# A change to a kernel

A Trainium2 kernel in raw Bass. Each change is traced through the code before it is run; then its result is given, and at the end why.

## The kernel

This version passes the check below. Parts that the changes do not touch are left out, as marked.

~~~python
from contextlib import ExitStack
import concourse.bass as bass
from concourse import mybir
F32 = mybir.dt.float32
I32 = mybir.dt.int32
ALU = mybir.AluOpType
ACT = mybir.ActivationFunctionType
AX = mybir.AxisListType
P = 128
TB = 68
GT = 4
BIG = 1e38
FAR = float(1 << 20)
def egat_kernel(nc, x, src, dst, edge_attr, W_ni, W_nj, W_fij, W_node, attn, bias, out):
    N, D = x.shape
    E = src.shape[0]
    L, H, _ = attn.shape
    HD = H * D
    C = D + 1
    HC = H * C
    K = C + 2 * D
    DST0, EF0 = C, C + D
    NB = -(-E // (P * TB))
    NB += NB % 2
    T = NB * TB
    NP = NB // 2
    NG = TB // GT
    FULL = E // T
    REST = E - FULL * T
    NQ = 125
    NCOL = N // NQ
    M = H + D
    assert NQ * NCOL == N and TB % GT == 0 and HD == P and FULL < P and E < P * T
    SLOPE = 0.2
    PAD = P * T - E
    PADR = 98
    assert PAD * D % PADR == 0 and PAD * D // PADR <= TB * HC
    nf_tab = nc.dram_tensor("nf_tab", (N, C), F32, kind="Internal").ap()
    ef_tab = nc.dram_tensor("ef_tab", (P * T, D), F32, kind="Internal").ap()
    edge_first = nc.dram_tensor("edge_first", (P * T, D), F32, kind="Internal").ap()
    u_tab = nc.dram_tensor("u_tab", (P * T, HC), F32, kind="Internal").ap()
    m_tab = nc.dram_tensor("m_tab", (P * T, H), F32, kind="Internal").ap()
    dst_tab = nc.dram_tensor("dst_tab", (P, T), F32, kind="Internal").ap()
    run_tab = nc.dram_tensor("run_tab", (N + 1, 1), F32, kind="Internal").ap()
    ef_blk = ef_tab.rearrange("(p t) d -> p (t d)", t=T)
    first_blk = edge_first.rearrange("(p t) d -> p (t d)", t=T)
    u_blk = u_tab.rearrange("(p t) c -> p (t c)", t=T)
    m_blk = m_tab.rearrange("(p t) h -> p (t h)", t=T)
    with ExitStack() as ctx:
        def sb(name, shape, dt=F32):
            return ctx.enter_context(nc.sbuf_tensor(name, shape, dt))
        def ps(name, shape):
            return ctx.enter_context(nc.psum_tensor(name, shape, F32))
        def sem(name):
            return ctx.enter_context(nc.semaphore(name))
        rows = [sb(f"rows{s}", [P, TB * K]) for s in range(2)]
        rows3 = [r[:, :].rearrange("p (t k) -> p t k", k=K) for r in rows]
        first_st = sb("first_st", [P, TB * D])
        ef_st = sb("ef_st", [P, TB * D])
        ef_new = [sb(f"ef_new{s}", [P, TB * D]) for s in range(2)]
        U = [sb(f"U{s}", [P, TB * HC]) for s in range(2)]
# ... lines 62 to 77 left out
        nf3 = nf[:, :].rearrange("q (b c) -> q b c", c=C)
        x_sb = sb("x_sb", [NQ, NCOL * D])
        w_edge = sb("w_edge", [K, HD])
        w_out = sb("w_out", [P, M])
# ... lines 82 to 85 left out
        has_edge = sb("has_edge", [NQ, NCOL])
        d1_idx = sb("d1_idx", [P, 1], I32)
        joined = sb("joined", [P, P])
        apart = sb("apart", [P, P])
        end_get = sb("end_get", [P, 1], I32)
# ... lines 91 to 95 left out
        m_in = sb("m_in", [P, H])
# ... lines 97 to 102 left out
        rden = sb("rden", [NQ, NCOL * H])
# ... lines 104 to 106 left out
        n_ps = ps("n_ps", [P, 2 * GT * P])
        z4 = U[0][0:NQ, 0:NCOL * HC].rearrange("q (b h c) -> q b h c", h=H, c=C)
        s4 = U[1][0:NQ, 0:NCOL * HD].rearrange("q (b h d) -> q b h d", h=H, d=D)
        dcol = U[0][:, 0:T + 1].bitcast(I32)
        dcolf = U[1][:, 0:T + 1]
        xmp = jw[:, 0:P].bitcast(I32)
        first_f, next_f, node_f, part_f = (rden[:, a * NCOL:(a + 1) * NCOL] for a in range(4))
        mean = m_spread[0:NQ, 0:NCOL]
        var = m_spread[0:NQ, NCOL:2 * NCOL]
        xc = ef_new[0][0:NQ, 0:NCOL * D].rearrange("q (b d) -> q b d", d=D)
        xsq = ef_new[1][0:NQ, 0:NCOL * D].rearrange("q (b d) -> q b d", d=D)
        x3 = x_sb[:, :].rearrange("q (b d) -> q b d", d=D)
        first3 = first_st[:, :].rearrange("p (t d) -> p t d", d=D)
        sc3 = [a[:, :].rearrange("p (t h) -> p t h", h=H) for a in sc]
        mx3 = [a[:, :].rearrange("p (t h) -> p t h", h=H) for a in mx]
        zeroed = sem("zeroed")
# ... lines 123 to 126 left out
        prep = sem("prep")
        lasts_t = sem("lasts_t")
        rooted = sem("rooted")
        dst_out = sem("dst_out")
        chunk_idx = sem("chunk_idx")
        chunk_in = [sem(f"chunk_in{s}") for s in range(2)]
        counted = sem("counted")
        run_out = sem("run_out")
        run_in = sem("run_in")
        run_end_in = sem("run_end_in")
        first_zero = sem("first_zero")
        nf_ready = sem("nf_ready")
        tab_out = sem("tab_out")
        w_in = sem("w_in")
# ... lines 141 to 156 left out
        ef_out = [sem(f"ef_out{s}") for s in range(2)]
# ... lines 158 to 162 left out
        u_out = [sem(f"u_out{s}") for s in range(2)]
        sliced = sem("sliced")
        normed = sem("normed")
# ... lines 166 to 171 left out
        u_in_ready = sem("u_in_ready")
        j_exp2 = sem("j_exp2")
        u_fixed = sem("u_fixed")
        z_in = sem("z_in")
        nd = sem("nd")
        s_turned = sem("s_turned")
        sT_ready = sem("sT_ready")
        n_ready = sem("n_ready")
        x_out = sem("x_out")
        passed = {e: sem(f"passed_{e}") for e in ("sp", "pool", "pe")}
        EFI = (16, 32)
        UI = (32, 16)
        DB = NQ
        AHEAD = 2
        HEAD = (NG + 1) // 2
        LEAKY_EVERY = 16
        def steps(i, span, last, turn, edges, scores):
            for jj in span:
                for stage, q in ((turn, jj + AHEAD), (edges, jj + 1), (scores, jj)):
                    for m in (2 * q, 2 * q + 1):
                        if m >= 0 and not (last and m >= 2 * NG):
                            stage(i + m // (2 * NG), m // NG % 2, m % NG)
        part_groups = [5, 4, 4, 2, NG - 15]
        part_of = [a for a, n in enumerate(part_groups) for _ in range(n)]
        groups = [range(g, min(g + GT, NCOL)) for g in range(0, NCOL, GT)]
        JS, NS = 11, 4
        WI = 16 * (4 + 2 * H)
        with nc.Block() as block:
            @block.sync
            def _(eng):
                eng.wait_ge(zeroed, 3)
                eng.dma_start(dcol[0:FULL, 1:T + 1],
                              dst[0:FULL * T].rearrange("(p t) -> p t", t=T)).then_inc(dst_in, 16)
                eng.dma_start(dcol[FULL:FULL + 1, 1:REST + 1],
                              dst[FULL * T:E].rearrange("(p t) -> p t", p=1)).then_inc(dst_in, 16)
# ... lines 207 to 209 left out
                eng.dma_start(src_sb[0:FULL, :],
                              src[0:FULL * T].rearrange("(p t) -> p t", t=T)).then_inc(src_in, 16)
                eng.dma_start(src_sb[FULL:FULL + 1, 0:REST],
                              src[FULL * T:E].rearrange("(p t) -> p t", p=1)).then_inc(src_in, 16)
                eng.dma_start(x_sb[:, :],
                              x.rearrange("(q b) d -> q (b d)", b=NCOL)).then_inc(x_in, 16)
                eng.wait_ge(prep, 1)
                eng.dma_start(dst_tab[:, :], U[1][:, 1:T + 1]).then_inc(dst_out, 16)
                eng.dma_start(ef_tab[0:FULL * T, :].rearrange("(p t) d -> p (t d)", t=T),
                              edge_attr[0:FULL * T, :].rearrange("(p t) d -> p (t d)", t=T)
                              ).then_inc(ef_out[0], 16)
                eng.dma_start(ef_tab[FULL * T:E, :], edge_attr[FULL * T:E, :]
                              ).then_inc(ef_out[1], 16)
                eng.wait_ge(prep, 12)
                eng.dma_start(run_tab[0:N, :].rearrange("(q b) o -> q (b o)", b=NCOL),
                              rden[:, 0:NCOL]).then_inc(run_out, 16)
                eng.dma_start(run_tab[N:N + 1, :], u_end[0:1, 0:1]).then_inc(run_out, 16)
                eng.wait_ge(run_out, 32)
                eng.dma_start(rden[:, NCOL:2 * NCOL],
                              run_tab[1:N + 1, :].rearrange("(q b) o -> q (b o)", b=NCOL)
                              ).then_inc(run_in, 16)
                eng.wait_ge(zeroed, 6)
                w = TB * HC
                eng.dma_start(first_blk[:, 0:w], U[0][:, :]).then_inc(u_out[0], 16)
                eng.dma_start(first_blk[:, w:2 * w], U[0][:, :]).then_inc(u_out[0], 16)
                eng.dma_start(first_blk[:, 2 * w:T * D], U[1][:, 0:T * D - 2 * w]
                              ).then_inc(u_out[1], 16)
                eng.dma_start(ef_tab[E:P * T, :].rearrange("a d -> (a d)")
                              .rearrange("(r w) -> r w", r=PADR),
                              U[1][0:PADR, 0:PAD * D // PADR]).then_inc(ef_out[1], 16)
                eng.wait_ge(u_out[0], UI[0])
                eng.wait_ge(u_out[1], UI[1])
                eng.wait_ge(ef_out[1], EFI[1])
                eng.sem_inc(first_zero, 1)
                with eng.Fori(0, L, 1) as l:
                    eng.wait_ge(w_used, l + 1)
                    eng.wait_ge(o_ready, l * (NB * NG) + 2)
                    eng.sem_inc(passed["sp"], 1)
                    lw = bass.ds(l, 1)
                    def one(ap):
                        return ap.rearrange("a b c -> (a b) c")
# ... lines 251 to 257 left out
                                      allow_slow_non_contiguous=True).then_inc(w_in, 16)
                        eng.dma_start(w_node[h * D:(h + 1) * D, :],
                                      one(W_node[lw, :, h * D:(h + 1) * D])).then_inc(w_in, 16)
                    eng.wait_ge(nf_ready, l + 1)
                    eng.dma_start(nf_tab.rearrange("(q b) c -> q (b c)", b=NCOL), nf[:, :]
                                  ).then_inc(tab_out, 16)
                    eng.wait_ge(ef_out[0], l * (16 * NP) + EFI[0])
                    eng.sem_inc(passed["sp"], 1)
                    eng.wait_ge(ef_out[1], l * (16 * NP) + EFI[1])
                    eng.wait_ge(first_out, l * (16 * NCOL) + 16 * NCOL)
                    eng.sem_inc(passed["sp"], 1)
                    def load(k, col):
                        eng.wait_ge(ef_spread, k)
                        eng.dma_start(ef_st[:, :], ef_blk[:, bass.ds(col, TB * D)]
                                      ).then_inc(ef_in, 16)
                        eng.wait_ge(dst_spread, k * D)
                        eng.dma_start(first_st[:, :], first_blk[:, bass.ds(col, TB * D)]
                                      ).then_inc(first_in, 16)
                    def store(k, b):
                        s = k[1]
                        eng.wait_ge(sums_done, k[0] * HC + (l + (HC + 1)))
                        eng.dma_start(u_blk[:, bass.ds(b * (TB * HC), TB * HC)], U[s][:, :]
                                      ).then_inc(u_out[s], 16)
                        eng.dma_start(m_blk[:, bass.ds(b * (TB * H), TB * H)], mx[s][:, H:]
                                      ).then_inc(u_out[s], 16)
                    load(l * NB + 1, 0)
                    load(l * NB + 2, TB * D)
                    with eng.Fori(0, NP - 1, 1) as i:
                        for s in range(2):
                            k = l * NB + i * 2 + s
                            load(k + 3, (i * 2 + (s + 2)) * (TB * D))
                            store((k, s), i * 2 + s)
                    for s in range(2):
                        store((l * NB + (NB - 2 + s), s), NB - 2 + s)
                eng.wait_ge(nf_ready, L + 2)
                eng.dma_start(out.rearrange("(q b) d -> q (b d)", b=NCOL), x_sb[:, :]
                              ).then_inc(x_out, 16)
                eng.wait_ge(x_out, 16)
                eng.wait_ge(ef_out[0], EFI[0] + 16 * NP * L)
                eng.wait_ge(ef_out[1], EFI[1] + 16 * NP * L)
            @block.gpsimd
            def _(eng):
# ... lines 300 to 303 left out
                eng.iota(end_get[:, :], pattern=[[0, 1]], base=0, channel_multiplier=T
                         ).then_inc(made, 1)
                eng.wait_ge(dst_out, 16)
                eng.wait_ge(chunk_idx, 1)
                for b in range(NCOL):
                    if b >= 2:
                        eng.wait_ge(counted, b - 1)
                    eng.indirect_dma_start(rows[b % 2][0:NQ, 0:T], None, dst_tab[:, :],
                                           bass.IndirectOffsetOnAxis(
                                               ap=last_idx[:, b:b + 1], axis=0)
                                           ).then_inc(chunk_in[b % 2], 16)
                eng.wait_ge(run_out, 32)
                eng.wait_ge(prep, 13)
                eng.indirect_dma_start(m_in[:, 0:1], None, run_tab[:, :],
                                       bass.IndirectOffsetOnAxis(ap=d1_idx[:, 0:1], axis=0)
                                       ).then_inc(run_end_in, 16)
                eng.wait_ge(prep, 30)
                eng.wait_ge(src_in, 32)
                eng.wait_ge(first_zero, 1)
                with eng.Fori(0, L, 1) as l:
                    eng.wait_ge(nf_ready, l + 1)
                    eng.sem_inc(passed["pool"], 1)
                    for b in range(NCOL):
                        eng.indirect_dma_start(edge_first[:, :],
                                               bass.IndirectOffsetOnAxis(
                                                   ap=first_idx[:, b:b + 1], axis=0),
                                               nf[:, b * C:b * C + D], None,
# ... lines 331 to 372 left out
                    for b in range(NCOL):
                        eng.indirect_dma_start(U[0][0:NQ, b * HC:(b + 1) * HC], None,
                                               u_tab[:, :],
                                               bass.IndirectOffsetOnAxis(
                                                   ap=last_idx[:, b:b + 1], axis=0)
                                               ).then_inc(z_in, 16)
            @block.tensor
            def _(eng):
                eng.wait_ge(prep, 3)
# ... lines 382 to 385 left out
                with eng.Fori(0, L, 1) as l:
# ... lines 387 to 403 left out
                    def edges(i, s, g):
                        n, y = (l * NB + i * 2 + s) * NG + g, (s * NG + g) % 2
                        eng.wait_ge(xT_ready, n + 3)
                        eng.wait_ge(lr_ready, n + 1)
                        eng.matmul(f_ps[y][:, :], w_edge[:, :], xT[y][0:K, :],
                                   start=True, stop=True).then_inc(f_ready, 1)
                    def scores(i, s, g):
                        n, y = (l * NB + i * 2 + s) * NG + g, (s * NG + g) % 2
                        eng.wait_ge(lr_ready, n + 3)
                        eng.wait_ge(sc_ready, n * 2 + 2)
                        for u in range(GT):
                            mm = eng.matmul(o_ps[y][:, u * M:(u + 1) * M],
                                            lr[y][:, u * P:(u + 1) * P], w_out[:, :],
                                            start=True, stop=True)
                        mm.then_inc(o_ready, 1)
# ... lines 419 to 431 left out
                    mm.then_inc(jw_turned, 1)
                    eng.wait_ge(j, l * JS + 5)
                    for h in range(H):
                        mm = eng.matmul(o_ps[0][:, h * C:(h + 1) * C],
                                        jwT[:, h * P:(h + 1) * P],
                                        U3[1][:, TB - 1, h * C:(h + 1) * C],
                                        start=True, stop=True)
                    mm.then_inc(u_in_ready, 1)
                    eng.wait_ge(nd, l * NS + 3)
                    def node_turn(n):
                        if n >= 2:
                            eng.wait_ge(sT_ready, l * len(groups) + (n - 1))
                        for u, b in enumerate(groups[n]):
                            mm = eng.transpose(xT_ps[n % 2][:, u * DB:(u + 1) * DB],
                                               U[1][0:NQ, b * HD:(b + 1) * HD],
                                               ident[0:NQ, 0:NQ])
                        mm.then_inc(s_turned, 1)
                    node_turn(0)
                    for n in range(len(groups)):
                        if n + 1 < len(groups):
                            node_turn(n + 1)
                        eng.wait_ge(sT_ready, l * len(groups) + (n + 1))
                        for u, b in enumerate(groups[n]):
                            mm = eng.matmul(n_ps[0:NQ, b * D:(b + 1) * D],
                                            xT[n % 2][:, u * DB:(u + 1) * DB], w_mean[:, :],
                                            start=True, stop=True)
                        mm.then_inc(n_ready, 1)
            @block.scalar
            def _(eng):
                eng.sem_inc(xT_ready, 2)
                eng.sem_inc(sc_ready, 4)
                eng.sem_inc(ef_spread, 1)
                eng.wait_ge(normed, 5)
                eng.activation(var, var, ACT.Sqrt).then_inc(rooted, 1)
                with eng.Fori(0, L, 1) as l:
                    def spread(k, s):
                        eng.wait_ge(ef_in, k * 16 + 16)
                        eng.wait_ge(turned, k * NG + NG)
                        eng.activation(rows3[s][:, :, EF0:K],
                                       ef_st[:, :].rearrange("p (t d) -> p t d", d=D),
                                       ACT.Copy).then_inc(ef_spread, 1)
                    def take_xT(i, s, g):
                        n, y = (l * NB + i * 2 + s) * NG + g, (s * NG + g) % 2
                        eng.wait_ge(turned, n + 2 * NG + 1)
                        eng.wait_ge(f_ready, n + 1)
                        eng.activation(xT[y][0:K, :], xT_ps[y][0:K, :], ACT.Copy
                                       ).then_inc(xT_ready, 1)
                    def weigh(k):
                        eng.wait_ge(expo_done, k * 3 + 3)
                        eng.activation(wts[:, :, :], expo[:, :, :], ACT.Exp).then_inc(wts_ready, 1)
                    def lower(i, s, g, first):
                        if s == 0 and g == 2 and not first:
                            weigh(l * NB + i * 2 - 1)
                        n, y = (l * NB + i * 2 + s) * NG + g, (s * NG + g) % 2
                        eng.wait_ge(f_ready, n + 3)
                        eng.wait_ge(lr_ready, n + 1)
                        eng.activation(f_low[y][:, :], f_ps[y][:, :], ACT.Copy, scale=SLOPE
                                       ).then_inc(f_low_ready, 1)
# ... lines 490 to 535 left out
            def _(eng):
                def wide(ap, shape):
                    return ap.broadcast_to(shape)
                eng.memset(dcol, N).then_inc(zeroed, 1)
                eng.memset(src_sb[:, :], 0).then_inc(zeroed, 1)
                eng.wait_ge(zeroed, 2)
                eng.memset(dcol[0:1, 0:1], -1).then_inc(zeroed, 1)
                eng.memset(u_end[:, :], float(E)).then_inc(zeroed, 1)
                eng.sem_inc(lr_ready, 2)
                eng.sem_inc(prod_done, 4)
                eng.sem_inc(dst_spread, D)
                eng.wait_ge(dst_in, 48)
                eng.tensor_copy(dcolf, dcol).then_inc(prep, 1)
                eng.wait_ge(made, 3)
                eng.tensor_scalar(ident[:, :], xmp, 0.0, None, ALU.is_equal).then_inc(prep, 1)
                eng.wait_ge(prep, 1)
                eng.tensor_copy(jwT[:, 0:P], wide(dcolf[:, T:T + 1], [P, P])).then_inc(prep, 1)
                eng.tensor_tensor(same[:, :], dcolf[:, 1:T + 1], dcolf[:, 0:T], ALU.is_equal
                                  ).then_inc(prep, 1)
# ... lines 555 to 569 left out
                eng.tensor_copy(last_idx[:, :], part_f).then_inc(chunk_idx, 1)
                eng.tensor_scalar(jwT[:, P:2 * P], xmp, 0.0, None, ALU.is_lt).then_inc(prep, 1)
                eng.wait_ge(prep, 9)
                eng.scalar_tensor_tensor(joined[:, :], f_ps[0][:, 0:P], dcolf[:, 1:2],
                                         jwT[:, P:2 * P], ALU.is_equal, ALU.mult
                                         ).then_inc(prep, 1)
                eng.wait_ge(prep, 10)
                eng.tensor_scalar(apart[:, :], joined[:, :], -1.0, BIG, ALU.add, ALU.mult
                                  ).then_inc(prep, 1)
                for b in range(NCOL):
                    eng.wait_ge(chunk_in[b % 2], 16 * (b // 2 + 1))
                    eng.tensor_scalar(U[0][0:NQ, (b % 2) * T:(b % 2 + 1) * T],
                                      rows[b % 2][0:NQ, 0:T], node_f[:, b:b + 1], None,
                                      ALU.is_lt, ALU.add, accum_out=first_f[:, b:b + 1]
                                      ).then_inc(counted, 1)
                eng.wait_ge(counted, NCOL)
                eng.scalar_tensor_tensor(first_f, part_f, float(T), first_f, ALU.mult, ALU.add
                                         ).then_inc(prep, 1)
                eng.tensor_scalar(d1_idx[:, :], dcolf[:, 1:2], 1.0, float(N), ALU.add, ALU.min
                                  ).then_inc(prep, 1)
                eng.wait_ge(dst_out, 16)
                eng.tensor_copy(m_in[:, 1:2], end_get[:, :]).then_inc(prep, 1)
                eng.tensor_scalar(m_in[:, 2:3], dcolf[:, 1:2], float(N - 1), None, ALU.min
                                  ).then_inc(prep, 1)
                eng.wait_ge(prep, 15)
                eng.memset(U[0][:, :], 0.0).then_inc(zeroed, 1)
                eng.memset(U[1][:, :], 0.0).then_inc(zeroed, 1)
                eng.wait_ge(x_in, 16)
                wide_q = [NQ, NCOL, D]
                eng.tensor_reduce(mean, x3, AX.X, ALU.add).then_inc(normed, 1)
                eng.wait_ge(normed, 1)
                eng.tensor_scalar(mean, mean, 1.0 / D, None, ALU.mult).then_inc(normed, 1)
                eng.wait_ge(normed, 2)
                mean_w = wide(mean.rearrange("q (b o) -> q b o", o=1), wide_q)
                var_w = wide(var.rearrange("q (b o) -> q b o", o=1), wide_q)
                eng.tensor_tensor(xc, x3, mean_w, ALU.subtract).then_inc(normed, 1)
                eng.wait_ge(normed, 3)
                eng.tensor_tensor(xsq, xc, xc, ALU.mult).then_inc(normed, 1)
                eng.wait_ge(normed, 4)
                eng.tensor_reduce(var, xsq, AX.X, ALU.add).then_inc(prep, 1)
                eng.wait_ge(prep, 16)
                eng.tensor_scalar(var, var, 1.0 / D, 1e-5, ALU.mult, ALU.add).then_inc(normed, 1)
                eng.wait_ge(rooted, 1)
                eng.reciprocal(var, var).then_inc(normed, 1)
                eng.wait_ge(normed, 6)
                eng.tensor_tensor(xc, xc, var_w, ALU.mult).then_inc(normed, 1)
                eng.wait_ge(normed, 7)
                eng.memset(nf3[:, :, D:C], 1.0)
                eng.tensor_scalar(nf3[:, :, 0:D], xc, 0.0, None, ALU.max).then_inc(nf_ready, 1)
                eng.memset(w_out[:, :], 0.0).then_inc(prep, 1)
                eng.wait_ge(prep, 17)
                eng.tensor_reduce(w_out[:, H:M], ident[:, :].rearrange("p (h d) -> p d h", d=D),
                                  AX.X, ALU.add).then_inc(prep, 1)
                eng.wait_ge(prep, 18)
                eng.tensor_scalar(w_out[:, H:M], w_out[:, H:M], 1.0 / H, None, ALU.mult
                                  ).then_inc(w_used, 1)
                eng.wait_ge(run_in, 16)
                eng.wait_ge(run_end_in, 16)
                eng.tensor_tensor(has_edge[:, :], first_f, next_f, ALU.is_lt).then_inc(prep, 1)
                eng.wait_ge(prep, 19)
                eng.scalar_tensor_tensor(last_idx[:, :], next_f, -1.0, has_edge[:, :],
                                         ALU.add, ALU.mult).then_inc(prep, 1)
                eng.tensor_scalar(part_f, has_edge[:, :], -FAR, FAR, ALU.mult, ALU.add
                                  ).then_inc(prep, 1)
                eng.wait_ge(prep, 21)
                eng.tensor_tensor(first_idx[:, :], part_f, first_f, ALU.add).then_inc(prep, 1)
                col, here = m_end[:, 0:1], m_end[:, 1:2]
                eng.scalar_tensor_tensor(col, m_in[:, 0:1], -1.0, m_in[:, 1:2],
                                         ALU.add, ALU.subtract).then_inc(prep, 1)
                eng.wait_ge(prep, 23)
                eng.tensor_scalar(here, col, 0.0, None, ALU.is_ge).then_inc(prep, 1)
                eng.wait_ge(prep, 24)
                eng.scalar_tensor_tensor(here, col, float(T), here, ALU.is_lt, ALU.mult
                                         ).then_inc(prep, 1)
                eng.wait_ge(prep, 25)
                eng.tensor_tensor(m_end[:, 2:3], col, here, ALU.mult).then_inc(prep, 1)
                eng.tensor_scalar(m_end[:, 3:4], here, -FAR, FAR, ALU.mult, ALU.add
                                  ).then_inc(prep, 1)
                eng.wait_ge(prep, 27)
                eng.tensor_tensor(end_get[:, :], m_in[:, 1:2], m_end[:, 2:3], ALU.add
                                  ).then_inc(prep, 1)
                eng.scalar_tensor_tensor(end_put[:, :], m_in[:, 0:1], -1.0, m_end[:, 3:4],
                                         ALU.add, ALU.add).then_inc(prep, 1)
                eng.tensor_copy(d1_idx[:, :], m_in[:, 2:3]).then_inc(prep, 1)
                eng.wait_ge(prep, 30)
                with eng.Fori(0, L, 1) as l:
                    eng.wait_ge(w_in, l * WI + WI)
                    eng.tensor_scalar(w_mean[:, :], w_node[:, :], 1.0 / H, None, ALU.mult
# ... lines 658 to 660 left out
                    def slice_b(k, col, s):
                        eng.tensor_copy(same_b[s][:, :], same[:, bass.ds(col, TB)]
                                        ).then_inc(sliced, 1)
                        eng.tensor_copy(cut_b[s][:, :], cut[:, bass.ds(col, TB)]
                                        ).then_inc(sliced, 1)
                    def spread_dst(k, s, first):
                        eng.wait_ge(first_in, k * 16 + 16)
                        eng.wait_ge(turned, k * NG + NG)
                        eng.wait_ge(sliced, k * 2 + 2)
                        eng.wait_ge(dst_spread, k * D + D)
                        for d in range(D):
                            before = (nf_d1[:, d:d + 1] if first
                                      else rows3[1 - s][:, TB - 1, DST0 + d:DST0 + d + 1])
                            eng.tensor_tensor_scan(rows3[s][:, :, DST0 + d], same_b[s][:, :],
                                                   first3[:, :, d], before,
                                                   ALU.mult, ALU.add).then_inc(dst_spread, 1)
                    def leaky2(n):
                        for y in range(2):
                            eng.wait_ge(f_low_ready, n + (y + 1))
                            eng.wait_ge(o_ready, n + (y + 1))
                            eng.tensor_tensor(lr[y][:, :], f_ps[y][:, :], f_low[y][:, :], ALU.max
                                              ).then_inc(lr_ready, 1)
# ... lines 683 to 781 left out
                    eng.tensor_tensor(u_in3, o_ps[0][:, 0:HC].rearrange("p (h c) -> p h c", h=H),
                                      w_j[0], ALU.mult).then_inc(j, 1)
                    eng.tensor_tensor(u_end3, u_end3, w_j[1], ALU.mult).then_inc(j, 1)
                    eng.wait_ge(j, l * JS + 10)
                    eng.tensor_tensor(u_end[:, :], u_end[:, :], u_in[:, :], ALU.add
                                      ).then_inc(j, 1)
                    eng.wait_ge(z_in, l * (16 * NCOL) + 16 * NCOL)
                    rden3 = rden[:, :].rearrange("q (b h) -> q b h", h=H)
                    eng.reciprocal(rden3, z4[:, :, :, D]).then_inc(nd, 1)
                    eng.wait_ge(nd, l * NS + 1)
                    eng.tensor_tensor(rden3, rden3,
                                      wide(has_edge[:, :].rearrange("q (b o) -> q b o", o=1),
                                           [NQ, NCOL, H]), ALU.mult).then_inc(nd, 1)
                    eng.wait_ge(nd, l * NS + 2)
                    eng.tensor_tensor(s4, z4[:, :, :, 0:D],
                                      wide(rden[:, :].rearrange("q (b h o) -> q b h o", h=H, o=1),
                                           [NQ, NCOL, H, D]), ALU.mult).then_inc(nd, 1)
                    eng.wait_ge(n_ready, l * len(groups) + len(groups))
                    bank = 2 * GT * P // 2 // D
                    for a, z in ((0, bank), (bank, NCOL)):
                        cp = eng.tensor_copy(nf3[:, a:z, 0:D],
                                             n_ps[0:NQ, a * D:z * D]
                                             .rearrange("q (b d) -> q b d", d=D))
                        if a == 0:
                            cp.then_inc(nd, 1)
                    cp.then_inc(nf_ready, 1)
                eng.wait_ge(nf_ready, L + 1)
                eng.tensor_tensor(x3, x3, nf3[:, :, 0:D], ALU.add).then_inc(nf_ready, 1)
_INS = ['x', 'src', 'dst', 'edge_attr_32', 'L0_gnn_W_ni', 'L0_gnn_W_nj', 'L0_gnn_W_fij',
        'L0_gnn_W_node', 'L0_gnn_attn', 'L0_gnn_bias']
def kernel(**inputs):
# ... lines 813 to 818 left out
    for name in _INS:
        a = _np.ascontiguousarray(inputs[name])
        arrays[f"in_{name}_dram"] = a
        args.append(nc.dram_tensor(f"in_{name}_dram", a.shape, _mybir.dt.from_np(a.dtype),
                                   kind="ExternalInput").ap())
    args.append(nc.dram_tensor("out_0_dram", inputs['x'].shape, _mybir.dt.float32,
# ... lines 825 to 829 left out
~~~

## The check

Each version is built for the chip and then run in the instruction-level simulator with its race detector on. The run must end, and the outputs must be finite and agree with the reference within bounds. A version can fail by a data race, a semaphore race, a deadlock, NaN or inf, wrong values, a read of memory that it has not written, or a refusal by the build. The simulator fills memory that was never written with NaN and refuses most reads of bytes that still belong to an earlier tile.

## Change 1, to the kernel above

~~~diff
--- before.py
+++ after.py
@@ -34,7 +34,7 @@
     SLOPE = 0.2
     PAD = P * T - E
     PADR = 98
-    assert PAD * D % PADR == 0 and PAD * D // PADR <= TB * HC
+    assert PAD * D % PADR == 0 and PAD * D // PADR <= TB * D
     nf_tab = nc.dram_tensor("nf_tab", (N, C), F32, kind="Internal").ap()
     ef_tab = nc.dram_tensor("ef_tab", (P * T, D), F32, kind="Internal").ap()
     edge_first = nc.dram_tensor("edge_first", (P * T, D), F32, kind="Internal").ap()
@@ -116,6 +116,11 @@
         xc = ef_new[0][0:NQ, 0:NCOL * D].rearrange("q (b d) -> q b d", d=D)
         xsq = ef_new[1][0:NQ, 0:NCOL * D].rearrange("q (b d) -> q b d", d=D)
         x3 = x_sb[:, :].rearrange("q (b d) -> q b d", d=D)
+        per = TB * K // T
+        slots = ([rows[a][0:NQ, c * T:(c + 1) * T] for a in range(2) for c in range(per)]
+                 + [U[1][0:NQ, T + 1 + c * T:T + 1 + (c + 1) * T]
+                    for c in range((TB * HC - T - 1) // T)])
+        assert len(slots) >= NCOL and NCOL % 5 == 0
         first3 = first_st[:, :].rearrange("p (t d) -> p t d", d=D)
         sc3 = [a[:, :].rearrange("p (t h) -> p t h", h=H) for a in sc]
         mx3 = [a[:, :].rearrange("p (t h) -> p t h", h=H) for a in mx]
@@ -129,12 +134,11 @@
         rooted = sem("rooted")
         dst_out = sem("dst_out")
         chunk_idx = sem("chunk_idx")
-        chunk_in = [sem(f"chunk_in{s}") for s in range(2)]
+        chunk_in = [sem(f"chunk_in{w}") for w in range(5)]
         counted = sem("counted")
         run_out = sem("run_out")
         run_in = sem("run_in")
         run_end_in = sem("run_end_in")
-        first_zero = sem("first_zero")
         nf_ready = sem("nf_ready")
         tab_out = sem("tab_out")
         w_in = sem("w_in")
@@ -172,15 +176,15 @@
         u_in_ready = sem("u_in_ready")
         j_exp2 = sem("j_exp2")
         u_fixed = sem("u_fixed")
-        z_in = sem("z_in")
+        z_in = [sem(f"z_in{a}") for a in range(3)]
         nd = sem("nd")
         s_turned = sem("s_turned")
         sT_ready = sem("sT_ready")
         n_ready = sem("n_ready")
         x_out = sem("x_out")
         passed = {e: sem(f"passed_{e}") for e in ("sp", "pool", "pe")}
-        EFI = (16, 32)
-        UI = (32, 16)
+        EFI = (48, 16)
+        UI = (16 * NP, 16 * NP)
         DB = NQ
         AHEAD = 2
         HEAD = (NG + 1) // 2
@@ -194,7 +198,14 @@
         part_groups = [5, 4, 4, 2, NG - 15]
         part_of = [a for a, n in enumerate(part_groups) for _ in range(n)]
         groups = [range(g, min(g + GT, NCOL)) for g in range(0, NCOL, GT)]
-        JS, NS = 11, 4
+        parts = [range(0, 2), range(2, 4), range(4, len(groups))]
+        part_cols = [range(groups[p[0]][0], groups[p[-1]][-1] + 1) for p in parts]
+        col_part = [a for a, cols in enumerate(part_cols) for _ in cols]
+        NPART = len(parts)
+        assert part_cols[2][0] * D == GT * P
+        JS, NS = 11, 3 * NPART
+        WAVES = 5
+        WCOLS = NCOL // WAVES
         WI = 16 * (4 + 2 * H)
         with nc.Block() as block:
             @block.sync
@@ -215,11 +226,6 @@
                               x.rearrange("(q b) d -> q (b d)", b=NCOL)).then_inc(x_in, 16)
                 eng.wait_ge(prep, 1)
                 eng.dma_start(dst_tab[:, :], U[1][:, 1:T + 1]).then_inc(dst_out, 16)
-                eng.dma_start(ef_tab[0:FULL * T, :].rearrange("(p t) d -> p (t d)", t=T),
-                              edge_attr[0:FULL * T, :].rearrange("(p t) d -> p (t d)", t=T)
-                              ).then_inc(ef_out[0], 16)
-                eng.dma_start(ef_tab[FULL * T:E, :], edge_attr[FULL * T:E, :]
-                              ).then_inc(ef_out[1], 16)
                 eng.wait_ge(prep, 12)
                 eng.dma_start(run_tab[0:N, :].rearrange("(q b) o -> q (b o)", b=NCOL),
                               rden[:, 0:NCOL]).then_inc(run_out, 16)
@@ -228,19 +234,6 @@
                 eng.dma_start(rden[:, NCOL:2 * NCOL],
                               run_tab[1:N + 1, :].rearrange("(q b) o -> q (b o)", b=NCOL)
                               ).then_inc(run_in, 16)
-                eng.wait_ge(zeroed, 6)
-                w = TB * HC
-                eng.dma_start(first_blk[:, 0:w], U[0][:, :]).then_inc(u_out[0], 16)
-                eng.dma_start(first_blk[:, w:2 * w], U[0][:, :]).then_inc(u_out[0], 16)
-                eng.dma_start(first_blk[:, 2 * w:T * D], U[1][:, 0:T * D - 2 * w]
-                              ).then_inc(u_out[1], 16)
-                eng.dma_start(ef_tab[E:P * T, :].rearrange("a d -> (a d)")
-                              .rearrange("(r w) -> r w", r=PADR),
-                              U[1][0:PADR, 0:PAD * D // PADR]).then_inc(ef_out[1], 16)
-                eng.wait_ge(u_out[0], UI[0])
-                eng.wait_ge(u_out[1], UI[1])
-                eng.wait_ge(ef_out[1], EFI[1])
-                eng.sem_inc(first_zero, 1)
                 with eng.Fori(0, L, 1) as l:
                     eng.wait_ge(w_used, l + 1)
                     eng.wait_ge(o_ready, l * (NB * NG) + 2)
@@ -258,12 +251,11 @@
                                       allow_slow_non_contiguous=True).then_inc(w_in, 16)
                         eng.dma_start(w_node[h * D:(h + 1) * D, :],
                                       one(W_node[lw, :, h * D:(h + 1) * D])).then_inc(w_in, 16)
-                    eng.wait_ge(nf_ready, l + 1)
+                    eng.wait_ge(nf_ready, l * NPART + NPART)
                     eng.dma_start(nf_tab.rearrange("(q b) c -> q (b c)", b=NCOL), nf[:, :]
                                   ).then_inc(tab_out, 16)
                     eng.wait_ge(ef_out[0], l * (16 * NP) + EFI[0])
                     eng.sem_inc(passed["sp"], 1)
-                    eng.wait_ge(ef_out[1], l * (16 * NP) + EFI[1])
                     eng.wait_ge(first_out, l * (16 * NCOL) + 16 * NCOL)
                     eng.sem_inc(passed["sp"], 1)
                     def load(k, col):
@@ -281,6 +273,7 @@
                         eng.dma_start(m_blk[:, bass.ds(b * (TB * H), TB * H)], mx[s][:, H:]
                                       ).then_inc(u_out[s], 16)
                     load(l * NB + 1, 0)
+                    eng.wait_ge(ef_out[1], l * (16 * NP) + EFI[1])
                     load(l * NB + 2, TB * D)
                     with eng.Fori(0, NP - 1, 1) as i:
                         for s in range(2):
@@ -289,7 +282,7 @@
                             store((k, s), i * 2 + s)
                     for s in range(2):
                         store((l * NB + (NB - 2 + s), s), NB - 2 + s)
-                eng.wait_ge(nf_ready, L + 2)
+                eng.wait_ge(nf_ready, (L + 1) * NPART + 1)
                 eng.dma_start(out.rearrange("(q b) d -> q (b d)", b=NCOL), x_sb[:, :]
                               ).then_inc(x_out, 16)
                 eng.wait_ge(x_out, 16)
@@ -306,24 +299,24 @@
                 eng.wait_ge(dst_out, 16)
                 eng.wait_ge(chunk_idx, 1)
                 for b in range(NCOL):
-                    if b >= 2:
-                        eng.wait_ge(counted, b - 1)
-                    eng.indirect_dma_start(rows[b % 2][0:NQ, 0:T], None, dst_tab[:, :],
+                    eng.indirect_dma_start(slots[b], None, dst_tab[:, :],
                                            bass.IndirectOffsetOnAxis(
                                                ap=last_idx[:, b:b + 1], axis=0)
-                                           ).then_inc(chunk_in[b % 2], 16)
+                                           ).then_inc(chunk_in[b // WCOLS], 16)
                 eng.wait_ge(run_out, 32)
                 eng.wait_ge(prep, 13)
                 eng.indirect_dma_start(m_in[:, 0:1], None, run_tab[:, :],
                                        bass.IndirectOffsetOnAxis(ap=d1_idx[:, 0:1], axis=0)
                                        ).then_inc(run_end_in, 16)
-                eng.wait_ge(prep, 30)
+                eng.wait_ge(prep, 27)
                 eng.wait_ge(src_in, 32)
-                eng.wait_ge(first_zero, 1)
+                eng.wait_ge(u_out[0], UI[0])
+                eng.wait_ge(u_out[1], UI[1])
                 with eng.Fori(0, L, 1) as l:
-                    eng.wait_ge(nf_ready, l + 1)
-                    eng.sem_inc(passed["pool"], 1)
                     for b in range(NCOL):
+                        if b == part_cols[col_part[b]][0]:
+                            eng.wait_ge(nf_ready, l * NPART + (col_part[b] + 1))
+                            eng.sem_inc(passed["pool"], 1)
                         eng.indirect_dma_start(edge_first[:, :],
                                                bass.IndirectOffsetOnAxis(
                                                    ap=first_idx[:, b:b + 1], axis=0),
@@ -375,7 +368,7 @@
                                                u_tab[:, :],
                                                bass.IndirectOffsetOnAxis(
                                                    ap=last_idx[:, b:b + 1], axis=0)
-                                               ).then_inc(z_in, 16)
+                                               ).then_inc(z_in[col_part[b]], 16)
             @block.tensor
             def _(eng):
                 eng.wait_ge(prep, 3)
@@ -437,8 +430,10 @@
                                         U3[1][:, TB - 1, h * C:(h + 1) * C],
                                         start=True, stop=True)
                     mm.then_inc(u_in_ready, 1)
-                    eng.wait_ge(nd, l * NS + 3)
                     def node_turn(n):
+                        for a, p in enumerate(parts):
+                            if n == p[0]:
+                                eng.wait_ge(nd, l * NS + 3 * (a + 1))
                         if n >= 2:
                             eng.wait_ge(sT_ready, l * len(groups) + (n - 1))
                         for u, b in enumerate(groups[n]):
@@ -446,9 +441,10 @@
                                                U[1][0:NQ, b * HD:(b + 1) * HD],
                                                ident[0:NQ, 0:NQ])
                         mm.then_inc(s_turned, 1)
-                    node_turn(0)
                     for n in range(len(groups)):
-                        if n + 1 < len(groups):
+                        if any(n == p[0] for p in parts):
+                            node_turn(n)
+                        if not any(n == p[-1] for p in parts):
                             node_turn(n + 1)
                         eng.wait_ge(sT_ready, l * len(groups) + (n + 1))
                         for u, b in enumerate(groups[n]):
@@ -461,7 +457,21 @@
                 eng.sem_inc(xT_ready, 2)
                 eng.sem_inc(sc_ready, 4)
                 eng.sem_inc(ef_spread, 1)
-                eng.wait_ge(normed, 5)
+                eng.wait_ge(zeroed, 5)
+                eng.wait_ge(dst_out, 16)
+                for b in range(NB):
+                    eng.dma_start(first_blk[:, b * TB * D:(b + 1) * TB * D], first_st[:, :]
+                                  ).then_inc(u_out[b % 2], 16)
+                eng.dma_start(ef_tab[E:P * T, :].rearrange("a d -> (a d)")
+                              .rearrange("(r w) -> r w", r=PADR),
+                              first_st[0:PADR, 0:PAD * D // PADR]).then_inc(ef_out[0], 16)
+                eng.dma_start(ef_tab[FULL * T:E, :], edge_attr[FULL * T:E, :]
+                              ).then_inc(ef_out[0], 16)
+                attr_blk = edge_attr[0:FULL * T, :].rearrange("(p t) d -> p (t d)", t=T)
+                for a, z in ((0, TB * D), (TB * D, T * D)):
+                    eng.dma_start(ef_blk[0:FULL, a:z], attr_blk[:, a:z]
+                                  ).then_inc(ef_out[1 if a else 0], 16)
+                eng.wait_ge(normed, 6)
                 eng.activation(var, var, ACT.Sqrt).then_inc(rooted, 1)
                 with eng.Fori(0, L, 1) as l:
                     def spread(k, s):
@@ -541,6 +551,7 @@
                 eng.wait_ge(zeroed, 2)
                 eng.memset(dcol[0:1, 0:1], -1).then_inc(zeroed, 1)
                 eng.memset(u_end[:, :], float(E)).then_inc(zeroed, 1)
+                eng.memset(first_st[:, :], 0.0).then_inc(zeroed, 1)
                 eng.sem_inc(lr_ready, 2)
                 eng.sem_inc(prod_done, 4)
                 eng.sem_inc(dst_spread, D)
@@ -576,24 +587,6 @@
                 eng.wait_ge(prep, 10)
                 eng.tensor_scalar(apart[:, :], joined[:, :], -1.0, BIG, ALU.add, ALU.mult
                                   ).then_inc(prep, 1)
-                for b in range(NCOL):
-                    eng.wait_ge(chunk_in[b % 2], 16 * (b // 2 + 1))
-                    eng.tensor_scalar(U[0][0:NQ, (b % 2) * T:(b % 2 + 1) * T],
-                                      rows[b % 2][0:NQ, 0:T], node_f[:, b:b + 1], None,
-                                      ALU.is_lt, ALU.add, accum_out=first_f[:, b:b + 1]
-                                      ).then_inc(counted, 1)
-                eng.wait_ge(counted, NCOL)
-                eng.scalar_tensor_tensor(first_f, part_f, float(T), first_f, ALU.mult, ALU.add
-                                         ).then_inc(prep, 1)
-                eng.tensor_scalar(d1_idx[:, :], dcolf[:, 1:2], 1.0, float(N), ALU.add, ALU.min
-                                  ).then_inc(prep, 1)
-                eng.wait_ge(dst_out, 16)
-                eng.tensor_copy(m_in[:, 1:2], end_get[:, :]).then_inc(prep, 1)
-                eng.tensor_scalar(m_in[:, 2:3], dcolf[:, 1:2], float(N - 1), None, ALU.min
-                                  ).then_inc(prep, 1)
-                eng.wait_ge(prep, 15)
-                eng.memset(U[0][:, :], 0.0).then_inc(zeroed, 1)
-                eng.memset(U[1][:, :], 0.0).then_inc(zeroed, 1)
                 eng.wait_ge(x_in, 16)
                 wide_q = [NQ, NCOL, D]
                 eng.tensor_reduce(mean, x3, AX.X, ALU.add).then_inc(normed, 1)
@@ -606,52 +599,67 @@
                 eng.wait_ge(normed, 3)
                 eng.tensor_tensor(xsq, xc, xc, ALU.mult).then_inc(normed, 1)
                 eng.wait_ge(normed, 4)
-                eng.tensor_reduce(var, xsq, AX.X, ALU.add).then_inc(prep, 1)
-                eng.wait_ge(prep, 16)
+                eng.tensor_reduce(var, xsq, AX.X, ALU.add).then_inc(normed, 1)
+                eng.wait_ge(normed, 5)
                 eng.tensor_scalar(var, var, 1.0 / D, 1e-5, ALU.mult, ALU.add).then_inc(normed, 1)
                 eng.wait_ge(rooted, 1)
                 eng.reciprocal(var, var).then_inc(normed, 1)
-                eng.wait_ge(normed, 6)
+                eng.wait_ge(normed, 7)
                 eng.tensor_tensor(xc, xc, var_w, ALU.mult).then_inc(normed, 1)
-                eng.wait_ge(normed, 7)
+                eng.wait_ge(normed, 8)
                 eng.memset(nf3[:, :, D:C], 1.0)
-                eng.tensor_scalar(nf3[:, :, 0:D], xc, 0.0, None, ALU.max).then_inc(nf_ready, 1)
-                eng.memset(w_out[:, :], 0.0).then_inc(prep, 1)
-                eng.wait_ge(prep, 17)
+                eng.tensor_scalar(nf3[:, :, 0:D], xc, 0.0, None, ALU.max).then_inc(nf_ready, NPART)
+                eng.memset(w_out[:, :], 0.0).then_inc(normed, 1)
+                eng.wait_ge(normed, 9)
                 eng.tensor_reduce(w_out[:, H:M], ident[:, :].rearrange("p (h d) -> p d h", d=D),
-                                  AX.X, ALU.add).then_inc(prep, 1)
-                eng.wait_ge(prep, 18)
+                                  AX.X, ALU.add).then_inc(normed, 1)
+                eng.wait_ge(normed, 10)
                 eng.tensor_scalar(w_out[:, H:M], w_out[:, H:M], 1.0 / H, None, ALU.mult
                                   ).then_inc(w_used, 1)
+                for b in range(NCOL):
+                    if b % WCOLS == 0:
+                        eng.wait_ge(chunk_in[b // WCOLS], 16 * WCOLS)
+                    eng.tensor_scalar(U[0][0:NQ, (b % 2) * T:(b % 2 + 1) * T],
+                                      slots[b], node_f[:, b:b + 1], None,
+                                      ALU.is_lt, ALU.add, accum_out=first_f[:, b:b + 1]
+                                      ).then_inc(counted, 1)
+                eng.wait_ge(counted, NCOL)
+                eng.scalar_tensor_tensor(first_f, part_f, float(T), first_f, ALU.mult, ALU.add
+                                         ).then_inc(prep, 1)
+                eng.tensor_scalar(d1_idx[:, :], dcolf[:, 1:2], 1.0, float(N), ALU.add, ALU.min
+                                  ).then_inc(prep, 1)
+                eng.tensor_copy(m_in[:, 1:2], end_get[:, :]).then_inc(prep, 1)
+                eng.tensor_scalar(m_in[:, 2:3], dcolf[:, 1:2], float(N - 1), None, ALU.min
+                                  ).then_inc(prep, 1)
                 eng.wait_ge(run_in, 16)
                 eng.wait_ge(run_end_in, 16)
                 eng.tensor_tensor(has_edge[:, :], first_f, next_f, ALU.is_lt).then_inc(prep, 1)
-                eng.wait_ge(prep, 19)
+                eng.wait_ge(prep, 16)
                 eng.scalar_tensor_tensor(last_idx[:, :], next_f, -1.0, has_edge[:, :],
                                          ALU.add, ALU.mult).then_inc(prep, 1)
                 eng.tensor_scalar(part_f, has_edge[:, :], -FAR, FAR, ALU.mult, ALU.add
                                   ).then_inc(prep, 1)
-                eng.wait_ge(prep, 21)
+                eng.wait_ge(prep, 18)
                 eng.tensor_tensor(first_idx[:, :], part_f, first_f, ALU.add).then_inc(prep, 1)
                 col, here = m_end[:, 0:1], m_end[:, 1:2]
                 eng.scalar_tensor_tensor(col, m_in[:, 0:1], -1.0, m_in[:, 1:2],
                                          ALU.add, ALU.subtract).then_inc(prep, 1)
-                eng.wait_ge(prep, 23)
+                eng.wait_ge(prep, 20)
                 eng.tensor_scalar(here, col, 0.0, None, ALU.is_ge).then_inc(prep, 1)
-                eng.wait_ge(prep, 24)
+                eng.wait_ge(prep, 21)
                 eng.scalar_tensor_tensor(here, col, float(T), here, ALU.is_lt, ALU.mult
                                          ).then_inc(prep, 1)
-                eng.wait_ge(prep, 25)
+                eng.wait_ge(prep, 22)
                 eng.tensor_tensor(m_end[:, 2:3], col, here, ALU.mult).then_inc(prep, 1)
                 eng.tensor_scalar(m_end[:, 3:4], here, -FAR, FAR, ALU.mult, ALU.add
                                   ).then_inc(prep, 1)
-                eng.wait_ge(prep, 27)
+                eng.wait_ge(prep, 24)
                 eng.tensor_tensor(end_get[:, :], m_in[:, 1:2], m_end[:, 2:3], ALU.add
                                   ).then_inc(prep, 1)
                 eng.scalar_tensor_tensor(end_put[:, :], m_in[:, 0:1], -1.0, m_end[:, 3:4],
                                          ALU.add, ALU.add).then_inc(prep, 1)
                 eng.tensor_copy(d1_idx[:, :], m_in[:, 2:3]).then_inc(prep, 1)
-                eng.wait_ge(prep, 30)
+                eng.wait_ge(prep, 27)
                 with eng.Fori(0, L, 1) as l:
                     eng.wait_ge(w_in, l * WI + WI)
                     eng.tensor_scalar(w_mean[:, :], w_node[:, :], 1.0 / H, None, ALU.mult
@@ -785,27 +793,26 @@
                     eng.wait_ge(j, l * JS + 10)
                     eng.tensor_tensor(u_end[:, :], u_end[:, :], u_in[:, :], ALU.add
                                       ).then_inc(j, 1)
-                    eng.wait_ge(z_in, l * (16 * NCOL) + 16 * NCOL)
                     rden3 = rden[:, :].rearrange("q (b h) -> q b h", h=H)
-                    eng.reciprocal(rden3, z4[:, :, :, D]).then_inc(nd, 1)
-                    eng.wait_ge(nd, l * NS + 1)
-                    eng.tensor_tensor(rden3, rden3,
-                                      wide(has_edge[:, :].rearrange("q (b o) -> q b o", o=1),
-                                           [NQ, NCOL, H]), ALU.mult).then_inc(nd, 1)
-                    eng.wait_ge(nd, l * NS + 2)
-                    eng.tensor_tensor(s4, z4[:, :, :, 0:D],
-                                      wide(rden[:, :].rearrange("q (b h o) -> q b h o", h=H, o=1),
-                                           [NQ, NCOL, H, D]), ALU.mult).then_inc(nd, 1)
-                    eng.wait_ge(n_ready, l * len(groups) + len(groups))
-                    bank = 2 * GT * P // 2 // D
-                    for a, z in ((0, bank), (bank, NCOL)):
-                        cp = eng.tensor_copy(nf3[:, a:z, 0:D],
-                                             n_ps[0:NQ, a * D:z * D]
-                                             .rearrange("q (b d) -> q b d", d=D))
-                        if a == 0:
-                            cp.then_inc(nd, 1)
-                    cp.then_inc(nf_ready, 1)
-                eng.wait_ge(nf_ready, L + 1)
+                    for a, cols in enumerate(part_cols):
+                        c, n = slice(cols[0], cols[-1] + 1), len(cols)
+                        eng.wait_ge(z_in[a], l * (16 * n) + 16 * n)
+                        eng.reciprocal(rden3[:, c, :], z4[:, c, :, D]).then_inc(nd, 1)
+                        eng.wait_ge(nd, l * NS + (3 * a + 1))
+                        eng.tensor_tensor(rden3[:, c, :], rden3[:, c, :],
+                                          wide(has_edge[:, c].rearrange("q (b o) -> q b o", o=1),
+                                               [NQ, n, H]), ALU.mult).then_inc(nd, 1)
+                        eng.wait_ge(nd, l * NS + (3 * a + 2))
+                        eng.tensor_tensor(s4[:, c, :, :], z4[:, c, :, 0:D],
+                                          wide(rden3[:, c, :]
+                                               .rearrange("q b (h o) -> q b h o", o=1),
+                                               [NQ, n, H, D]), ALU.mult).then_inc(nd, 1)
+                        eng.wait_ge(n_ready, l * len(groups) + (parts[a][-1] + 1))
+                        eng.tensor_copy(nf3[:, c, 0:D],
+                                        n_ps[0:NQ, c.start * D:c.stop * D]
+                                        .rearrange("q (b d) -> q b d", d=D)
+                                        ).then_inc(nf_ready, 1)
+                eng.wait_ge(nf_ready, (L + 1) * NPART)
                 eng.tensor_tensor(x3, x3, nf3[:, :, 0:D], ALU.add).then_inc(nf_ready, 1)
 _INS = ['x', 'src', 'dst', 'edge_attr_32', 'L0_gnn_W_ni', 'L0_gnn_W_nj', 'L0_gnn_W_fij',
         'L0_gnn_W_node', 'L0_gnn_attn', 'L0_gnn_bias']
~~~

### Trace

1. The hunks in order.
- The PADR assert bound becomes `TB * D`.
- `slots` is added over rows[0], rows[1] and the tail of U[1].
- `chunk_in` becomes five semaphores, `z_in` three, and `first_zero` goes. EFI, UI and NS change, and `parts`, `part_cols` and `col_part` are added.
- sync: the ef_tab fill and the edge_first zeroing leave, nf_ready counts scale by NPART, and the ef_out[1] wait moves after the first `load`.
- gpsimd: gathers go to `slots` without `counted`, prep 30 becomes 27, u_out waits are added, and the scatter waits per part.
- tensor: node_turn goes per part. scalar: it issues the zeroing and ef_tab DMAs, and its wait becomes normed 6.
- vector: first_st gets a memset, the norm block moves before counting, the U memsets go, prep is renumbered, and the node tail runs in three parts.

2. Sizes. `part_cols[2][0] * D == GT * P` gives 16*D = 512, so D = 32, H = 4, C = 33, HC = 132, K = 97. The removed code needed 0 < T*D - 2*8976 <= 8976, so T is 680 or 816. At T = 680, per = 6596//680 = 9, giving 18 slots, plus (8976-681)//680 = 12. At 816 the count is 16 + 9 = 25. NCOL is above 16 and a multiple of 5. For NCOL = 20 the slots suffice. E is not printed, so the assert on PAD cannot be computed; it bounds the new source `first_st[0:PADR, ...]`, whose row is 2176 wide.

3. Do the slots collide? U[1] slots start at column T+1; `dcolf` is 0:T+1, so they are disjoint, and dst_tab's DMA is awaited by gpsimd (`dst_out`). The counting output is U[0] 0:2T, which no slot uses. The five waves each wait `16 * WCOLS`, the full count for four DMAs, so sharing one semaphore is sound: the Trainium skill's DMA page says only the full count proves landing. Every slot is written once, so dropping the `counted` wait opens no overwrite.

4. Next writers of rows and U. The layer gathers follow prep 27, after all counting. `spread` waits ef_in, whose load follows first_out, which follows the scatter after prep 27. The removed vector wait on dst_out protected U[1]; chunk_in now implies it, because gpsimd waited dst_out before the gathers. `m_in[:, 1:2]` reads end_get: vector waited `made, 3`, but part of the iotas is left out, so their number is not shown.

5. prep by hand: 11 after `apart`; first_f 12, d1_idx 13, m_in 14 and 15, has_edge 16 (wait 16), 17 and 18 (wait 18), first_idx 19, col 20 (wait 20), here 21, 22 (waits 21, 22), 23 and 24 (wait 24), 25, 26, 27 (wait 27). sync's 12 and gpsimd's 13 keep their meaning. The removed wait at 15 leaves no gap: first_f is covered by run_in, and m_in by wait 18.

6. normed: 1 to 4, the var reduce 5 (wait 5), scaling 6 (scalar waits 6), reciprocal 7, xc 8, memset 9, reduce 10. Each wait matches. Could vector block on scalar? Scalar first needs zeroed 5 and dst_out 16; both come from earlier vector work and sync. No cycle exists.

7. zeroed: dcol 1, src_sb 2, dcol[0] 3, u_end 4, first_st 5. The zeroing loop has NB DMAs, NP per semaphore, so UI = 16*NP each. gpsimd waits both before the first scatter, and the first load into first_st follows first_out, so no zeroing source is overwritten. The pad DMA also reads first_st; it counts in ef_out[0], which sync waits at 48.

8. ef_out[0] receives pad, tail and columns 0:TB*D, that is 48. ef_out[1] receives the rest, 16. `load(l*NB+1, 0)` reads columns 0:2176 of all rows, covered by 48; the next load waits ef_out[1]. Can another increment meet that wait at 16? An odd-block store needs block 1 loaded, which comes after. Block 0's store touches disjoint columns. For l > 0 the targets add 16*NP per layer, and each covers its own parity.

9. nf_ready: the first write adds 3, each part adds 1, so layer l starts complete at 3l+3. sync waits that; gpsimd waits 3l+1, 3l+2, 3l+3 at b = 0, 8, 16. Final: 3(L+1), then +1, matching sync. An early scatter of layer l+1 reads nf columns already written, while vector writes other columns. It writes edge_first, whose last load of layer l was consumed before the z gathers. `passed["pool"]` increment behind the nf_ready wait now runs three times per layer; no printed line waits on it. An increment of 3 on a vector instruction: the skill's "compute semaphores by 1" leaves a small doubt about acceptance.

10. Node tail. z_in[a] targets 16n(l+1) for n = 8, 8, 4, the exact DMAs per part. nd: 3 per part, NS = 9; the waits 3a+1 and 3a+2 order reciprocal, mask and product, and tensor waits 3(a+1). s4 of part 1 writes U[1] columns 1024:2048 while tensor reads 0:1024. For five groups the turns go (0,1), matmul 0, 1; (2,3), matmul 2, 3; (4), matmul 4. Each turn occurs once; turn 2 waits sT_ready 1 and turn 3 waits 2, protecting xT_ps. Seven groups give 4, 5, then 6, also once each.

11. PSUM bank: parts 0 and 1 share n_ps bank 0 (columns 0:256 and 256:512). Can tensor write part 1 while vector copies part 0? Tensor's turn 2 waits nd 6, incremented by part 1's product, issued after part 0's copy. The PSUM page calls the VectorE queue strict FIFO, and part 1's product ends behind that copy. Part 1's copy waits n_ready 4, so all bank 0 matmuls are finished; part 2 is bank 1 from column 512. No collision.

12. Do the removed U memsets feed any reader? z4 covers 0:NQ and is gathered fully, s4 is written before its transposes, and the printed stores follow sums_done. The lines filling U are left out, but nothing printed reads a zero from there; the old zero images are replaced by first_st.

13. Forecast: every renumbered count agrees and no printed access lost its order. The riskiest new access is the part 0 copy out of n_ps bank 0 against tensor's part 1 matmuls, closed by `eng.wait_ge(nd, l * NS + 3 * (a + 1))`. Residual doubt rests on unseen waits and on the increment of 3. A pass is expected.

Verdict before the run: it passes the check (chance of passing: 82 in 100).

### Result

The version failed with a data race.

~~~text
RaceCondition: Single-core race (core 0)
WRITE(U0) without proper synchronization with prior op WRITE(U0) which is DVE instruction #31, but this WRITE is only synchronized with DVE instructions through #29.
Prior Instruction I-3900 : DVE TensorScalarPtr wait:S[chunk_in0]>=80 out=[dt.float32@U0_set:[[8976, 125], [1, 816]], dt.float32@rden_set:[[100, 125], [1, 1]]] in=[dt.float32@rows0_set:[[6596, 125], [1, 816]], dt.float32@rden_set+50:[[100, 125], [1, 1]]] op0=AluOpType.is_lt reverse0=False op1=AluOpType.add reverse1=False apply_transpose=False is_tensor_scalar_addr=False is_scalar_tensor_tensor=False is_tensor_tensor_scan=False negate_second_output=False  update:S[counted]++1
Current Instruction I-3902 : DVE TensorScalarPtr out=[dt.float32@U0_set:[[8976, 125], [1, 816]], dt.float32@rden_set+2:[[100, 125], [1, 1]]] in=[dt.float32@rows0_set+1632:[[6596, 125], [1, 816]], dt.float32@rden_set+52:[[100, 125], [1, 1]]] op0=AluOpType.is_lt reverse0=False op1=AluOpType.add reverse1=False apply_transpose=False is_tensor_scalar_addr=False is_scalar_tensor_tensor=False is_tensor_tensor_scan=False negate_second_output=False  update:S[counted]++1
~~~

## Trying a fix

The message names two counting instructions on the Vector engine. The prior one, I-3900, waits `chunk_in0>=80` and reads rows0 at 0, so b = 0; the current one, I-3902, reads rows0 at 1632 = 2 * 816, so b = 2 and T = 816. Both write 125 by 816 elements at the start of U0, because the output is `U[0][0:NQ, (b % 2) * T:(b % 2 + 1) * T]`. The prior write is DVE #31, and the current one is ordered only through #29. Formerly gpsimd waited `counted` at b - 1 before gather b, and vector waited for that gather; removing this wait set off the fault. Trace step 3 checked only the gather targets. While the output keeps its two places, the repair must order count b behind count b - 2. A vector wait on `counted` does so and leaves the gathers free. The printed normalisation and node tail keep their own waits.

~~~diff
--- before.py
+++ after.py
@@ -620,4 +620,6 @@
                     if b % WCOLS == 0:
                         eng.wait_ge(chunk_in[b // WCOLS], 16 * WCOLS)
+                    if b >= 2:
+                        eng.wait_ge(counted, b - 1)
                     eng.tensor_scalar(U[0][0:NQ, (b % 2) * T:(b % 2 + 1) * T],
                                       slots[b], node_f[:, b:b + 1], None,
~~~

At b = 2 the wait asks for one count, which b = 0 supplies; generally b - 1 counts cover instructions 0 to b - 2, including the last writer of the same half of U0. All awaited increments come from earlier vector work, so no deadlock is added, and the 25 gathers still need no count. The other half and the separate `accum_out` columns do not overlap. The remaining risk is a later fault at left-out lines that this early stop hid. Chance of passing: 87 in 100.

The patched version passed the check.

The run confirms that ordering count b behind count b - 2 is enough for this check; the patched version was not run on a chip. The wait cures the fault: each half of U[0] is rewritten only after its last writer completes. It keeps the 25 gathers free of `counted`. "Checked only the gather targets" is too narrow: step 3 also compared the counting output with the slots. No other printed place shows the slip.

## Why change 1 failed

The rule, taken from the message, is that two writes of one DVE queue to the same bytes need a wait or an explicit drain between them. Before the change a chain through gpsimd supplied it: the `counted` wait before gather b, then vector's wait on `chunk_in` for that gather. The chain served the gather buffers and, without saying so, also ordered the compare outputs.

A chip would most likely compute the same values. No printed line reads the compare output, each `accum_out` has its own column, and the later users of U[0] follow `eng.wait_ge(counted, NCOL)`. The PSUM page of the Trainium skill also calls the VectorE queue strict FIFO. Not run on a chip.

The trace in hindsight. Step 3 went wrong at "Every slot is written once, so dropping the `counted` wait opens no overwrite." The sentence is about the gather destinations. The step had just named the output as U[0] 0:2T, but compared it with the slots and never with the output of an earlier count. Running b = 0 and b = 2 through the new loop shows equal output columns and no wait between them.

Step 13's "no printed access lost its order" is therefore false.

Steps 3 and 10 worked with NCOL = 20: four DMAs per wave and part sizes 8, 8, 4. The message gives 100 columns of rden, hence NCOL = 25, WCOLS = 5, sizes 8, 8, 9 and seven groups; T is 816, and the 25 slots of step 2 just suffice. The doubt in step 9 about an increment of 3 is settled for the check: the patched version keeps it and passes.

To carry over. When a change removes a cross-engine wait around a DMA buffer, also list the scratch outputs of the consuming Vector engine loop that rotate over few places, and check that each reuse is still ordered behind the completion of its previous writer by a wait or an explicit drain, even when both are on that one engine and even if nobody reads the output.
